# A change to a kernel

A Trainium2 kernel in raw Bass. Each change is traced through the code before it is run; then its result is given, and at the end why.

## The inputs

The reference program's inputs, by name, type and shape:

~~~text
x: float32 [8, 512, 256]
ctx_1024: float32 [8, 512, 256]
L0_xattn_Wq: float32 [256, 256]
L0_xattn_bq: float32 [256]
L0_xattn_Wk: float32 [256, 256]
L0_xattn_bk: float32 [256]
L0_xattn_Wv: float32 [256, 256]
L0_xattn_bv: float32 [256]
L0_xattn_Wo: float32 [256, 256]
L0_xattn_bo: float32 [256]
L0_ffn_W1: float32 [8, 1024, 256]
L0_ffn_b1: float32 [8, 1024]
L0_ffn_W2: float32 [8, 256, 1024]
L0_ffn_b2: float32 [8, 256]
~~~

## The kernel

This version passes the check below. Parts that the changes do not touch are left out, as marked.

~~~python
from contextlib import ExitStack
import concourse.bass as bass
from concourse import mybir
F32 = mybir.dt.float32
F32R = mybir.dt.float32r
ALU = mybir.AluOpType
ACT = mybir.ActivationFunctionType
AX = mybir.AxisListType
P = 128
B = 8
S = 512
D = 256
H = 16
HD = D // H
INTER = 1024
C = S // P
F = D // P
OC = INTER // P
QUADS = H // 4
UNITS = QUADS * 16
LEAD = 24
EPS = 1e-5
SCALE = float(HD) ** -0.5
# ... lines 24 to 29 stand in the diff
        def sb(name, shape, dt=F32):
            return stack.enter_context(nc.sbuf_tensor(name, shape, dt))
        def pb(name):
            return stack.enter_context(nc.psum_tensor(name, [P, S], F32))
        def sem(name):
            return stack.enter_context(nc.semaphore(name))
        ident = sb("ident", [P, P])
        ones = sb("ones", [P, P])
        half_lo = sb("half_lo", [P, 1])
        half_hi = sb("half_hi", [P, 1])
        neg_half = sb("neg_half", [P, C])
        wq_in = sb("wq_in", [P, F, D])
        wq = sb("wq", [P, F, D])
        wk = sb("wk", [P, F, D])
        wv = sb("wv", [P, F, D])
        wo = sb("wo", [P, F, D])
        bq_in = sb("bq_in", [P, 2])
        bqk = sb("bqk", [P, 2, 2])
        bv_all = sb("bv_all", [P, 2, D])
        bo_all = sb("bo_all", [P, D])
        x_in = sb("x_in", [P, C, D])
        x_bo_next = sb("x_bo_next", [P, C, D])
        x_bo = sb("x_bo", [P, C, D])
        ctx_in = sb("ctx_in", [P, F, S])
        normed = sb("normed", [P, C, D])
        normedT = sb("normedT", [P, F, S])
        stats = [sb(f"stats{i}", [P, C, 6]) for i in range(2)]
# ... lines 57 to 62 stand in the diff
        ks = sb("ks", [P, H, S], F32R)
        v_nat = sb("v_nat", [P, C, D])
        vs = sb("vs", [P, C, H, 32])
        neg_max = sb("neg_max", [P, 2, 16])
        max_hi = sb("max_hi", [16, P], F32R)
        max_lo = sb("max_lo", [16, P], F32R)
        probs = [sb(f"probs{i}", [P, 4, S]) for i in range(2)]
# ... lines 70 to 77 stand in the diff
        y_b = sb("y_b", [P, C, D])
        res = sb("res", [P, C, D])
        w1_in = sb("w1_in", [P, OC, D])
        w2_in = sb("w2_in", [P, OC, D])
        b1_in = sb("b1_in", [P, OC])
        b2_in = sb("b2_in", [1, D])
# ... lines 84 to 101 stand in the diff
        nat_done = sem("nat_done")
        pv_done = sem("pv_done")
        maxT_done = sem("maxT_done")
        xT_done = sem("xT_done")
        qk_done = sem("qk_done")
        v_done = sem("v_done")
        wo_done = sem("wo_done")
        b2_done = sem("b2_done")
        yT_done = sem("yT_done")
        z_done = sem("z_done")
        w21_done = sem("w21_done")
        exp_done = sem("exp_done")
        xT_ready = sem("xT_ready")
# ... lines 115 to 120 stand in the diff
        lo_ready = sem("lo_ready")
        maxhi_ready = sem("maxhi_ready")
# ... lines 123 to 138 stand in the diff
        yb_ready = sem("yb_ready")
        b2_step = sem("b2_step")
# ... lines 141 to 147 stand in the diff
        def wait_apart(eng, s, value):
            wait(eng, s, value)
            if not isinstance(value, int):
                eng.sem_inc(passed[eng.engine], 1)
# ... lines 152 to 160 left out
        def _(sp):
            def load_x(b):
                sp.dma_start(x_in[:, :, :], x[b].rearrange("(p c) d -> p c d", c=C)).then_inc(x_loaded, 16)
            def load_ctx(b):
                sp.dma_start(ctx_in[:, :, :], ctxT[b].rearrange("f p s -> p f s")).then_inc(ctx_loaded, 16)
            def load_ffn(b):
                sp.dma_start(w1_in[:, :, :], w1[b].rearrange("(p o) d -> p o d", o=OC)).then_inc(ffn_loaded, 16)
                sp.dma_start(w2_in[:, :, :], w2T[b].rearrange("(p o) d -> p o d", o=OC)).then_inc(ffn_loaded, 16)
                sp.dma_start(b1_in[:, :], b1[b].rearrange("(p o) -> p o", o=OC)).then_inc(ffn_loaded, 16)
                sp.dma_start(b2_in[:, :], b2[b].rearrange("(a d) -> a d", a=1)).then_inc(ffn_loaded, 16)
            def stack_quad(b, g):
                wait_apart(sp, lo_ready, 4 * b + 2 * (g // 2) + 2)
                wait_apart(sp, st_done, UNITS * (b - 1) + 16 * g + 16)
                rows = slice(64 * (g % 2), 64 * (g % 2) + 64)
                for s, halves in enumerate(SLOTS):
                    for which, dst in ((0, qs), (1, ks)):
                        src = (hi, lo)[halves[which]]
                        sp.dma_start(dst[16 * s:16 * s + 16, 4 * g:4 * g + 4, :].bitcast(F32),
                                     src[rows, which, g // 2, :].bitcast(F32)).then_inc(stacked[g], 16)
            def store_max(b, g):
                wait_apart(sp, max_ready, 4 * b + g + 1)
                wait_apart(sp, st_done, UNITS * (b - 1) + 16 * g + 16)
                for r, src in enumerate((max_hi, max_lo)):
                    dst = qs[MROW + r:MROW + r + 1, 4 * g:4 * g + 4, :].bitcast(F32)
                    sp.dma_start(dst.rearrange("a h (c t) -> a (h c) t", c=C),
                                 src[:, :].bitcast(F32)).then_inc(max_rows, 16)
            def store_out(b, half):
# ... lines 188 to 205 stand in the diff
                    load_x(b + 2)
# ... lines 207 to 243 stand in the diff
        @block.tensor
        def _(pe):
            mm = nc.tensor.matmul
            def nat(b, n):
                g, j, c = n // 16, n % 16 // 4, n % 4
# ... lines 249 to 256 stand in the diff
                h = 4 * g + j
                if u % 16 == 0:
                    wait(pe, max_rows, 32 * (4 * b + g + 1))
                wait(pe, exp_done, UNITS * b + u - 1)
                mm(st_bank[u % 2][:, :], ks[0:KS, h, kc * P:(kc + 1) * P], qs[0:KS, h, :],
                   start=True, stop=True).then_inc(st_done, 1)
            def pv(b, n):
# ... lines 264 to 276 stand in the diff
            def transposeT(bank, f, done):
                for c in range(C):
                    last = nc.tensor.transpose(misc[bank][:, c * P:(c + 1) * P],
                                               normed[:, c, f * P:(f + 1) * P], ident[:, :])
                last.then_inc(done, 1)
            def xT(b, f, bank):
                wait(pe, norm_ready[0], 4 * b + 4)
                transposeT(bank, f, xT_done)
            def yT(b, f, bank):
                wait(pe, norm_ready[1], 4 * b + 4)
                transposeT(bank, f, yT_done)
            def maxT(b, g, bank):
                wait(pe, max_done, UNITS * b + 16 * g + 16)
                nc.tensor.transpose(misc[bank][0:16, 0:P], neg_max[:, g % 2, :],
                                    ident[:, :]).then_inc(maxT_done, 1)
            def qk(b, i, bank, f):
                which, m = i % 2, i // 2
                if which == 0:
                    wait(pe, xT_ready, 2 * b + 2)
                src, w = (normedT, wq) if which == 0 else (ctx_in, wk)
                last = mm(misc[bank][:, :], w[:, f, m * P:(m + 1) * P], src[:, f, :],
                          start=(f == 0), stop=(f == F - 1))
                if f == F - 1:
                    last.then_inc(qk_done, 1)
            def v(b, c, bank):
                if c == 0:
                    wait(pe, ctx_loaded, 16 * (b + 1))
                for f in range(F):
                    last = mm(misc[bank][:, (c % 2) * D:(c % 2 + 1) * D], ctx_in[:, f, c * P:(c + 1) * P],
# ... lines 306 to 308 left out
            def wo_(b, c, bank):
                if c == 0:
                    wait(pe, attn_ready, 2 * b + 2)
                for f in range(F):
                    last = mm(misc[bank][:, (c % 2) * D:(c % 2 + 1) * D], attnT[:, f, c * P:(c + 1) * P],
                              wo[:, f, :], start=(f == 0), stop=(f == F - 1))
                if c % 2:
                    last.then_inc(wo_done, 1)
# ... lines 317 to 319 left out
            def z(b, c, bank):
                if c == 0:
                    wait(pe, yT_ready, 2 * b + 2)
                    wait(pe, w21_ready, b + 1)
                for f in range(F):
                    last = mm(misc[bank][:, (c % 2) * D:(c % 2 + 1) * D], normedT[:, f, c * P:(c + 1) * P],
                              w21[:, f, :], start=(f == 0), stop=(f == F - 1))
                if c % 2:
                    last.then_inc(z_done, 1)
            def w21_part(b, n, bank):
# ... lines 330 to 332 left out
                last = mm(misc[bank][:, f * D:(f + 1) * D], w1_in[:, o, f * P:(f + 1) * P], w2_in[:, o, :],
# ... lines 334 to 336 left out
            def jobs(b, u, post, prep):
# ... lines 338 to 347 left out
                if u == 10:
                    wait(pe, v_ready, 2 * b + 3 if prep else 0)
                    wait(pe, w21_ready, b)
                    maxT(b, 1, 0)
                if prep:
                    if u == 11:
                        wait(pe, v_ready, 2 * b + 4)
                        xT(b + 1, 0, 1)
# ... lines 356 to 408 stand in the diff
                    maxT(b, 3, 1)
                if u == 43:
                    wait(pe, out_ready, 2 * b if post else 0)
                    wait(pe, lo_ready, 4 * b + 8 if prep else 0)
                if 43 <= u < 59:
                    w21_part(b, u - 43, 0)
                if u == 59 and prep:
                    wait(pe, max_ready, 4 * b + 4)
                    maxT(b + 1, 0, 1)
            def turn(b, post, prep, load):
                for u in range(UNITS):
                    st(b, u)
                    n = u + LEAD
                    if n < UNITS:
                        nat(b, n)
                    elif prep:
                        nat(b + 1, n - UNITS)
                    if u % 4 == 2:
                        if u > 4:
                            pv(b, u // 4 - 1)
                        elif post:
# ... lines 430 to 450 stand in the diff
                    pe.wait_ge(v_ready, 2)
                    maxT(0, 0, 1)
            turns(pe, turn)
            pv(LAST, 15)
            pe.wait_ge(max_ready, 4 * B)
            wo_(LAST, 0, 1)
            wo_(LAST, 1, 1)
            pe.wait_ge(w21_ready, B)
            wo_(LAST, 2, 0)
            wo_(LAST, 3, 0)
            pe.wait_ge(y_ready, 2 * B)
            b2sum(LAST, 0)
            yT(LAST, 0, 1)
            pe.wait_ge(b2_ready, B)
            yT(LAST, 1, 0)
            for c in range(C):
                z(LAST, c, 1 - c // 2)
        @block.scalar
        def _(act):
            def exp(b, u):
                kc, j = u // 4, u % 4
# ... lines 472 to 474 left out
                act.activation(probs[kc % 2][:, j, :], st_bank[u % 2][:, :], ACT.Exp).then_inc(exp_done, 1)
            def xT_copy(b, f, bank):
                wait(act, xT_done, 2 * b + f + 1)
                wait(act, z_done, 2 * (b - 2))
                wait(act, qk_done, 4 * (b - 1) + 3)
                act.activation(normedT[:, f, :], misc[bank][:, :], ACT.Copy).then_inc(xT_ready, 1)
            def yT_copy(b, f, bank, prep):
                wait(act, yT_done, 2 * b + f + 1)
                wait(act, qk_done, 4 * (b + 2) + 3 if prep else 0)
                wait(act, z_done, 2 * b)
                act.activation(normedT[:, f, :], misc[bank][:, :], ACT.Copy).then_inc(yT_ready, 1)
            def hi_half(b, i, bank):
                which, m = i % 2, i // 2
                wait(act, qk_done, 4 * b + i + 1)
                for g in (2 * m, 2 * m + 1):
                    wait(act, stacked[g], 128 * b)
                act.activation(hi[:, which, m, :], misc[bank][:, :], ACT.Identity,
                               bias=bqk[:, which, m:m + 1]).then_inc(hi_ready, 1)
# ... lines 493 to 503 stand in the diff
                act.activation(b2_all[:, :], misc[0][:, 0:D], ACT.Copy).then_inc(b2_ready, 1)
            def w21_copy(b):
                wait(act, w21_done, b + 1)
                wait(act, z_done, 2 * b)
                act.activation(w21[:, :, :], misc[0][:, :].rearrange("p (f d) -> p f d", f=F),
                               ACT.Copy).then_inc(w21_ready, 1)
# ... lines 510 to 544 stand in the diff
        def _(dve):
            def row_max(b, n):
                g = n // 16
# ... lines 548 to 554 stand in the diff
                wait(dve, max_rows, 32 * (4 * b + g))
                dve.tensor_copy(max_hi[:, :], misc[bank][0:16, 0:P]).then_inc(maxhi_ready, 1)
                wait(dve, maxhi_ready, 4 * b + g + 1)
                dve.tensor_tensor(max_lo[:, :], misc[bank][0:16, 0:P], max_hi[:, :].bitcast(F32),
                                  ALU.subtract).then_inc(max_ready, 1)
            def statistics(which, b, src, c0, c1):
                wait(dve, aggr_done[which], 4 * b)
                for c in range(c0, c1):
                    dve.bn_stats(stats[which][:, c, :], src[:, c, :]).then_inc(stat_done[which], 1)
            def aggregate(which, b):
                wait(dve, stat_done[which], 4 * b + 4)
# ... lines 566 to 577 stand in the diff
                dve.scalar_tensor_tensor(lo[:, which, m, :], misc[bank][:, :], bqk[:, which, m:m + 1],
                                         hi[:, which, m, :].bitcast(F32), ALU.add,
                                         ALU.subtract).then_inc(lo_ready, 1)
            def v_copy(b, half, bank):
                wait(dve, v_done, 2 * b + half + 1)
                wait(dve, v_stacked, 4 * b)
                dve.tensor_tensor(v_nat[:, 2 * half:2 * half + 2, :],
                                  misc[bank][:, :].rearrange("p (c d) -> p c d", c=2), bv_all[:, :, :],
                                  ALU.add).then_inc(v_ready, 1)
            def odd_quad(b, pair):
                n = 2 * b + pair
# ... lines 589 to 606 stand in the diff
                wait(dve, yb_ready, b)
                wait(dve, norm_ready[1], 4 * b)
                dve.tensor_tensor(y[:, 2 * half:2 * half + 2, :],
                                  misc[bank][:, :].rearrange("p (c d) -> p c d", c=2),
                                  x_bo[:, 2 * half:2 * half + 2, :], ALU.add).then_inc(y_ready, 1)
                wait(dve, y_ready, 2 * b + half + 1)
                statistics(1, b, y, 2 * half, 2 * half + 2)
            def out_half(b, half, bank):
                wait(dve, z_done, 2 * b + half + 1)
                wait(dve, yb_ready, b + 1)
                wait(dve, stored, 32 * b)
                dve.tensor_tensor(res[:, 2 * half:2 * half + 2, :],
                                  misc[bank][:, :].rearrange("p (c d) -> p c d", c=2),
                                  y_b[:, 2 * half:2 * half + 2, :], ALU.add).then_inc(out_ready, 1)
            def turn(b, post, prep, load):
                for u in range(UNITS):
                    n = u + LEAD
                    if n < UNITS:
                        row_max(b, n)
                    elif prep:
                        row_max(b + 1, n - UNITS)
                    if prep:
                        if u in (0, 1):
                            if u == 0:
                                wait(dve, x_loaded, 16 * (b + 2))
# ... lines 632 to 675 stand in the diff
                        max_halves(b + 1, 0, 1)
            dve.memset(ones[:, :], 1.0).then_inc(dve_set, 1)
            dve.wait_ge(pool_set, 3)
            halves = ident[:, :].rearrange("p (j h d) -> p h j d", j=4, h=2)
            dve.tensor_reduce(half_lo[:, :], halves[:, 0], AX.XY, ALU.add).then_inc(dve_set, 1)
            dve.tensor_reduce(half_hi[:, :], halves[:, 1], AX.XY, ALU.add).then_inc(dve_set, 1)
# ... lines 682 to 697 stand in the diff
                row_max(0, n)
                if n == 19:
# ... lines 700 to 712 stand in the diff
        def _(pool):
            def inverse_root(which, b):
# ... lines 715 to 724 stand in the diff
                at = 16 * (g % 2)
                pool.tensor_copy(vs[:, :, 4 * g:4 * g + 4, at:at + 16],
                                 v_nat[:, :, 64 * g:64 * g + 64].rearrange("p c (h d) -> p c h d", h=4))\
# ... lines 728 to 734 stand in the diff
            def keep_next(b):
                wait(pool, x_loaded, 16 * (b + 1))
                wait(pool, xbo_ready, b)
                for c in range(C):
                    last = pool.tensor_tensor(x_bo_next[:, c, :], x_in[:, c, :], bo_all[:, :], ALU.add)
                last.then_inc(xbo_next_ready, 1)
            def keep(b):
                wait(pool, xbo_next_ready, b + 1)
                wait_apart(pool, y_ready, 2 * b)
                pool.tensor_copy(x_bo[:, :, :], x_bo_next[:, :, :]).then_inc(xbo_ready, 1)
            def add_b2(b):
                wait(pool, y_ready, 2 * b + 2)
                wait(pool, b2_ready, b + 1)
                wait(pool, out_ready, 2 * b)
                for c in range(C):
                    last = pool.tensor_tensor(y_b[:, c, :], y[:, c, :], b2_all[:, :], ALU.add)
                last.then_inc(yb_ready, 1)
            def b2_parts(b):
                wait(pool, ffn_loaded, 64 * (b + 1))
                wait(pool, b2_done, b)
                pool.tensor_tensor(b2_part[:, :, :], w2_in[:, :, :], b1_in[:, :].unsqueeze(2).to_broadcast([P, OC, D]),
                                   ALU.mult).then_inc(b2_step, 1)
                for k, width in enumerate((4, 2, 1)):
                    wait(pool, b2_step, 4 * b + k + 1)
                    pool.tensor_tensor(b2_part[:, 0:width, :], b2_part[:, 0:width, :],
                                       b2_part[:, width:2 * width, :], ALU.add).then_inc(b2_step, 1)
                wait(pool, b2_step, 4 * b + 4)
                pool.tensor_tensor(b2_part[0:1, 0, :], b2_part[0:1, 0, :], b2_in[:, :],
                                   ALU.add).then_inc(b2_part_ready, 1)
            def turn(b, post, prep, load):
                if prep:
                    inverse_root(0, b + 1)
# ... lines 767 to 781 stand in the diff
                    v_stack(b + 1, 2)
# ... lines 783 to 785 left out
            pool.affine_select(out=ident[:, :], in_=ident[:, :], compare_op=ALU.not_equal, fill=1.0, base=0,
# ... lines 787 to 794 stand in the diff
            turns(pool, turn)
            divide(LAST, 1)
            inverse_root(1, LAST)
            add_b2(LAST)
def kernel(**inputs):
# ... lines 800 to 803 left out
    def by_quad(w):
        return w.reshape((2, 2, 4, HD) + w.shape[1:]).swapaxes(2, 3).reshape(w.shape)
    wo_rows = a["L0_xattn_Wo"].T.reshape(2, 2, 4, HD, D).transpose(0, 2, 1, 3, 4).reshape(D, D)
    arrays = {
        "x": a["x"],
        "ctxT": a["ctx_1024"].transpose(0, 2, 1).reshape(B, F, P, S),
# ... lines 810 to 830 left out
~~~

## The check

Each version is built for the chip and then run in the instruction-level simulator with its race detector on. The run must end, and the outputs must be finite and agree with the reference within bounds. A version can fail by a data race, a semaphore race, a deadlock, NaN or inf, wrong values, a read of memory that it has not written, or a refusal by the build. The simulator fills memory that was never written with NaN and refuses most reads of bytes that still belong to an earlier tile.

## Change 1, to the kernel above

~~~diff
--- before.py
+++ after.py
@@ -24,6 +24,7 @@
 SLOTS = ((0, 0), (1, 0), (0, 1), (1, 1))
 ZROW, MROW = 64, 96
 KN, KS = MROW, MROW + 2
+NATS = 3
 LAST = B - 1
 def xattn_ffn(nc, x, ctxT, wqT, bq, wkT, bk, wvT, bv, woT, bo, w1, b1, w2T, b2, out):
     with ExitStack() as stack:
@@ -57,6 +58,7 @@
         mean_var = [sb(f"mean_var{i}", [P, C, 2]) for i in range(2)]
         var_eps = [sb(f"var_eps{i}", [P, C]) for i in range(2)]
         rstd = [sb(f"rstd{i}", [P, C]) for i in range(2)]
+        shift = [sb(f"shift{i}", [P, C]) for i in range(2)]
         hi = sb("hi", [P, 2, 2, S], F32R)
         lo = sb("lo", [P, 2, 2, S], F32R)
         qs = sb("qs", [P, H, S], F32R)
@@ -70,8 +72,9 @@
         even_ctx = sb("even_ctx", [P, S])
         even_sum = sb("even_sum", [P, S])
         pair_ctx = sb("pair_ctx", [P, S])
-        pair_sum = sb("pair_sum", [P, S])
-        sum_here = sb("sum_here", [P, S])
+        odd_sum = sb("odd_sum", [P, S])
+        sums = sb("sums", [P, 32])
+        inv_small = sb("inv_small", [P, 32])
         inv_sum = sb("inv_sum", [P, S])
         attnT = sb("attnT", [P, 2, S])
         y = sb("y", [P, C, D])
@@ -84,18 +87,24 @@
         b2_part = sb("b2_part", [P, OC, D])
         b2_all = sb("b2_all", [P, D])
         w21 = sb("w21", [P, F, D])
+        inv_dram = nc.dram_tensor("inv_dram", (4, 2, S), F32, kind="Internal").ap()
         st_bank = [pb("st0"), pb("st1")]
-        nat_bank = [pb("nat0"), pb("nat1")]
-        pv_bank = [pb("pv0"), pb("pv1")]
+        nat_bank = [pb(f"nat{i}") for i in range(NATS)]
+        pv_bank = pb("pv")
         misc = [pb("misc0"), pb("misc1")]
+        const_qk = sem("const_qk")
         const_in = sem("const_in")
         x_loaded = sem("x_loaded")
         ctx_loaded = sem("ctx_loaded")
         ffn_loaded = sem("ffn_loaded")
         stacked = [sem(f"stacked{g}") for g in range(QUADS)]
         max_rows = sem("max_rows")
+        sums_in = sem("sums_in")
+        inv_saved = sem("inv_saved")
+        inv_ready = sem("inv_ready")
         stored = sem("stored")
         pool_set = sem("pool_set")
+        rows_set = sem("rows_set")
         dve_set = sem("dve_set")
         act_set = sem("act_set")
         st_done = sem("st_done")
@@ -115,6 +124,7 @@
         yT_ready = sem("yT_ready")
         hi_ready = sem("hi_ready")
         even_out = sem("even_out")
+        odd_copied = sem("odd_copied")
         b2_ready = sem("b2_ready")
         w21_ready = sem("w21_ready")
         max_done = sem("max_done")
@@ -123,16 +133,15 @@
         max_ready = sem("max_ready")
         v_ready = sem("v_ready")
         odd_out = sem("odd_out")
-        sum_ready = sem("sum_ready")
+        recip_ready = sem("recip_ready")
         y_ready = sem("y_ready")
         out_ready = sem("out_ready")
         stat_done = [sem("xstat_done"), sem("ystat_done")]
         aggr_done = [sem("xaggr_done"), sem("yaggr_done")]
-        eps_done = [sem("xeps_done"), sem("yeps_done")]
+        root_step = [sem("xroot_step"), sem("yroot_step")]
         rstd_ready = [sem("xrstd_ready"), sem("yrstd_ready")]
         norm_ready = [sem("xnorm_ready"), sem("ynorm_ready")]
         v_stacked = sem("v_stacked")
-        inv_ready = sem("inv_ready")
         attn_ready = sem("attn_ready")
         xbo_next_ready = sem("xbo_next_ready")
         xbo_ready = sem("xbo_ready")
@@ -141,7 +150,8 @@
         b2_part_ready = sem("b2_part_ready")
         passed = {e.engine: sem(f"passed_{n}") for e, n in
                   ((nc.sync, "sp"), (nc.vector, "dve"), (nc.gpsimd, "pool"))}
-        CONSTS = 9 * 16
+        CONSTS_QK = 4 * 16
+        CONSTS = 5 * 16
         def wait(eng, s, value):
             if not (isinstance(value, int) and value <= 0):
                 eng.wait_ge(s, value)
@@ -188,18 +198,50 @@
                 wait_apart(sp, out_ready, 2 * b + half + 1)
                 sp.dma_start(out[b].rearrange("(p c) d -> p c d", c=C)[:, 2 * half:2 * half + 2, :],
                              res[:, 2 * half:2 * half + 2, :]).then_inc(stored, 16)
+            def gather_sums(b, pair):
+                n = 2 * b + pair
+                wait_apart(sp, even_out, 2 * n + 2)
+                wait_apart(sp, odd_copied, n + 1)
+                wait_apart(sp, recip_ready, n)
+                sp.dma_start(sums[0:64, :], even_sum[16:P:32, :]).then_inc(sums_in, 16)
+                sp.dma_start(sums[64:P, :], odd_sum[0:P:32, :]).then_inc(sums_in, 16)
+            def save_inverse(b, pair):
+                n = 2 * b + pair
+                wait_apart(sp, recip_ready, n + 1)
+                wait_apart(sp, inv_ready, 16 * n)
+                for t in range(2):
+                    sp.dma_start(inv_dram[:, t, :].rearrange("j (k i) -> j k i", i=32),
+                                 inv_small[64 * t:64 * t + 64, :]).then_inc(inv_saved, 16)
+            def spread_inverse(b, pair):
+                n = 2 * b + pair
+                wait_apart(sp, inv_saved, 32 * n + 32)
+                wait_apart(sp, attn_ready, n)
+                sp.dma_start(inv_sum[:, :],
+                             inv_dram.rearrange("j t s -> (j t) s").unsqueeze(1).to_broadcast([8, HD, S]))\
+                    .then_inc(inv_ready, 16)
             def turn(b, post, prep, load):
                 if post:
                     stack_quad(b, 3)
+                    gather_sums(b - 1, 1)
                     wait_apart(sp, w21_done, b)
                     wait_apart(sp, b2_part_ready, b)
                     load_ffn(b)
+                    save_inverse(b - 1, 1)
                 store_max(b, 1)
+                if post:
+                    spread_inverse(b - 1, 1)
                 if prep:
                     stack_quad(b + 1, 0)
                 store_max(b, 2)
                 if prep:
                     stack_quad(b + 1, 1)
+                gather_sums(b, 0)
+                if post:
+                    store_out(b - 1, 0)
+                    store_out(b - 1, 1)
+                save_inverse(b, 0)
+                spread_inverse(b, 0)
+                store_max(b, 3)
                 if load:
                     wait_apart(sp, norm_ready[0], 4 * (b + 2))
                     wait_apart(sp, xbo_next_ready, b + 2)
@@ -207,37 +249,34 @@
                     wait_apart(sp, v_done, 2 * (b + 2))
                     wait_apart(sp, qk_done, 4 * (b + 2))
                     load_ctx(b + 2)
-                if post:
-                    store_out(b - 1, 0)
-                    store_out(b - 1, 1)
-                store_max(b, 3)
                 if prep:
                     stack_quad(b + 1, 2)
                     store_max(b + 1, 0)
             load_x(0)
-            sp.dma_start(wq_in[:, :, :], wqT.rearrange("(f p) d -> p f d", p=P)).then_inc(const_in, 16)
-            sp.dma_start(bq_in[:, :], bq).then_inc(const_in, 16)
             load_ctx(0)
-            sp.dma_start(wk[:, :, :], wkT.rearrange("(f p) d -> p f d", p=P)).then_inc(const_in, 16)
-            sp.dma_start(bqk[:, 1, :], bk).then_inc(const_in, 16)
+            sp.dma_start(wq_in[:, :, :], wqT.rearrange("(f p) d -> p f d", p=P)).then_inc(const_qk, 16)
+            sp.dma_start(bq_in[:, :], bq).then_inc(const_qk, 16)
+            sp.dma_start(wk[:, :, :], wkT.rearrange("(f p) d -> p f d", p=P)).then_inc(const_qk, 16)
+            sp.dma_start(bqk[:, 1, :], bk).then_inc(const_qk, 16)
             sp.dma_start(wv[:, :, :], wvT.rearrange("(f p) d -> p f d", p=P)).then_inc(const_in, 16)
             for i in range(2):
                 sp.dma_start(bv_all[:, i, :], bv.partition_broadcast(P)).then_inc(const_in, 16)
             sp.dma_start(bo_all[:, :], bo.partition_broadcast(P)).then_inc(const_in, 16)
             sp.dma_start(wo[:, :, :], woT.rearrange("(f p) d -> p f d", p=P)).then_inc(const_in, 16)
-            load_ffn(0)
-            sp.wait_ge(dve_set, 8)
             for g in range(QUADS):
                 stack_quad(0, g)
-                if g == 0:
-                    sp.wait_ge(norm_ready[0], 4)
-                    sp.wait_ge(xbo_next_ready, 1)
-                    load_x(1)
-                    sp.wait_ge(v_done, 2)
-                    sp.wait_ge(qk_done, 4)
-                    load_ctx(1)
+            sp.wait_ge(norm_ready[0], 4)
+            sp.wait_ge(xbo_next_ready, 1)
+            load_x(1)
+            sp.wait_ge(v_done, 2)
+            sp.wait_ge(qk_done, 4)
+            load_ctx(1)
             store_max(0, 0)
+            load_ffn(0)
             turns(sp, turn)
+            gather_sums(LAST, 1)
+            save_inverse(LAST, 1)
+            spread_inverse(LAST, 1)
             store_out(LAST, 0)
             store_out(LAST, 1)
             sp.wait_ge(stored, 32 * B)
@@ -249,8 +288,8 @@
                 h = 4 * g + j
                 if n % 16 == 0:
                     wait(pe, stacked[g], 128 * (b + 1))
-                wait(pe, max_done, UNITS * b + n - 1)
-                mm(nat_bank[n % 2][:, :], qs[0:KN, h, c * P:(c + 1) * P], ks[0:KN, h, :],
+                wait(pe, max_done, UNITS * b + (0, -2, -1)[n] if n < NATS else UNITS * b + n - 2)
+                mm(nat_bank[n % NATS][:, :], qs[0:KN, h, c * P:(c + 1) * P], ks[0:KN, h, :],
                    start=True, stop=True).then_inc(nat_done, 1)
             def st(b, u):
                 g, kc, j = u // 16, u % 16 // 4, u % 4
@@ -264,13 +303,15 @@
                 g, kc = n // 4, n % 4
                 if kc == 0:
                     wait(pe, v_stacked, 4 * b + g + 1)
-                    if g % 2 == 0:
-                        wait(pe, even_out, 2 * (2 * b + g // 2))
+                    pair = 2 * b + g // 2
+                    if g % 2:
+                        wait(pe, even_out, 2 * pair + 2)
                     else:
-                        wait(pe, odd_out, 2 * (2 * b + g // 2))
+                        wait(pe, odd_out, pair)
+                        wait(pe, odd_copied, pair)
                 wait(pe, exp_done, UNITS * b + 4 * n + 4)
                 for j in range(4):
-                    last = mm(pv_bank[g % 2][32 * j:32 * j + 32, :], vs[:, kc, 4 * g + j, :],
+                    last = mm(pv_bank[32 * j:32 * j + 32, :], vs[:, kc, 4 * g + j, :],
                               probs[n % 2][:, j, :], start=(kc == 0), stop=(kc == 3),
                               tile_position=(0, 32 * j), skip_group_check=True)
                 last.then_inc(pv_done, 1)
@@ -356,53 +397,39 @@
                     if u == 12:
                         wait(pe, max_ready, 4 * b + 2)
                         xT(b + 1, 1, 0)
+                    if 14 <= u < 22:
+                        i, f = (u - 14) // 2, u % 2
+                        if i >= 2 and f == 0:
+                            wait(pe, lo_ready, 4 * b + i + 3)
+                        qk(b + 1, i, 1 - i % 2, f)
                 if post:
-                    if u == 14:
-                        wait(pe, xT_ready, 2 * b + 3 if prep else 0)
+                    if u == 22:
+                        wait(pe, lo_ready, 4 * b + 7 if prep else 0)
                         wait(pe, max_ready, 4 * b + 1)
-                    if u in (14, 15):
-                        wo_(b - 1, u - 14, 1)
-                    if u == 16:
-                        wait(pe, xT_ready, 2 * b + 4 if prep else 0)
+                    if u in (22, 23):
+                        wo_(b - 1, u - 22, 1)
+                    if u == 24:
+                        wait(pe, lo_ready, 4 * b + 8 if prep else 0)
                         wait(pe, max_ready, 4 * b + 2)
-                    if u in (16, 17):
-                        wo_(b - 1, u - 14, 0)
-                if prep:
-                    if u == 18:
-                        wait(pe, y_ready, 2 * b - 1 if post else 0)
-                    if u in (18, 19):
-                        qk(b + 1, 0, 1, u - 18)
-                    if u == 20:
-                        wait(pe, y_ready, 2 * b if post else 0)
-                    if u in (20, 21):
-                        qk(b + 1, 1, 0, u - 20)
-                    if u == 22:
-                        wait(pe, lo_ready, 4 * b + 5)
-                    if u in (22, 23):
-                        qk(b + 1, 2, 1, u - 22)
-                    if u == 24:
-                        wait(pe, lo_ready, 4 * b + 6)
                     if u in (24, 25):
-                        qk(b + 1, 3, 0, u - 24)
+                        wo_(b - 1, u - 22, 0)
                 if u == 26:
                     wait(pe, lo_ready, 4 * b + 7 if prep else 0)
                     wait(pe, y_ready, 2 * b - 1 if post else 0)
                     maxT(b, 2, 1)
                 if post:
                     if u == 28:
-                        wait(pe, lo_ready, 4 * b + 8 if prep else 0)
                         wait(pe, y_ready, 2 * b)
                         b2sum(b - 1, 0)
-                    if u == 30:
+                    if u == 33:
                         wait(pe, max_ready, 4 * b + 3)
                         yT(b - 1, 0, 1)
-                    if u == 31:
+                    if u == 34:
                         wait(pe, b2_ready, b)
                         yT(b - 1, 1, 0)
-                    if u in (33, 34):
-                        z(b - 1, u - 33, 1)
-                    if u in (35, 36):
-                        z(b - 1, u - 33, 0)
+                    if 36 <= u < 40:
+                        c = u - 36
+                        z(b - 1, c, 1 - c // 2)
                 if u == 42:
                     wait(pe, out_ready, 2 * b - 1 if post else 0)
                     wait(pe, max_ready, 4 * b + 3)
@@ -430,21 +457,23 @@
                             pv(b - 1, 15)
                     jobs(b, u, post, prep)
             pe.wait_ge(pool_set, 3)
-            pe.wait_ge(dve_set, 8)
-            pe.wait_ge(act_set, 2)
             xT(0, 0, 1)
             xT(0, 1, 0)
-            pe.wait_ge(const_in, CONSTS)
+            pe.wait_ge(act_set, 2)
+            pe.wait_ge(const_qk, CONSTS_QK)
             pe.wait_ge(ctx_loaded, 16)
             for i, bank in enumerate((1, 0, 1, 0)):
                 if i >= 2:
                     pe.wait_ge(lo_ready, i - 1)
                 for f in range(F):
                     qk(0, i, bank, f)
+            pe.wait_ge(const_in, CONSTS)
             for c in range(C):
                 if c % 2 == 0:
                     pe.wait_ge(lo_ready, 4 if c == 0 else 3)
                 v(0, c, c // 2)
+            pe.wait_ge(rows_set, 4)
+            pe.wait_ge(dve_set, 3)
             for n in range(LEAD):
                 nat(0, n)
                 if n == 18:
@@ -493,11 +522,21 @@
             def even_quad(b, pair):
                 n = 2 * b + pair
                 wait(act, pv_done, 16 * b + 8 * pair + 4)
-                wait(act, odd_out, 2 * n)
-                act.activation(even_ctx[:, :], pv_bank[0][:, :], ACT.Copy,
+                wait(act, odd_out, n)
+                wait(act, sums_in, 32 * n)
+                act.activation(even_ctx[:, :], pv_bank[:, :], ACT.Copy,
                                scale=half_lo[:, 0:1]).then_inc(even_out, 1)
-                act.activation(even_sum[:, :], pv_bank[0][:, :], ACT.Copy,
-                               scale=half_hi[:, 0:1]).then_inc(even_out, 1)
+                act.activation(even_sum[:, :], pv_bank[:, :], ACT.Copy).then_inc(even_out, 1)
+            def odd_quad(b, pair):
+                n = 2 * b + pair
+                wait(act, pv_done, 16 * b + 8 * pair + 8)
+                wait(act, sums_in, 32 * n)
+                act.activation(odd_sum[:, :], pv_bank[:, :], ACT.Copy).then_inc(odd_copied, 1)
+            def normalise(which, b, src, c0, c1):
+                wait(act, rstd_ready[which], b + 1)
+                for c in range(c0, c1):
+                    act.activation(normed[:, c, :], src[:, c, :], ACT.Identity, bias=shift[which][:, c:c + 1],
+                                   scale=rstd[which][:, c:c + 1]).then_inc(norm_ready[which], 1)
             def b2_copy(b):
                 wait(act, b2_done, b + 1)
                 wait(act, yb_ready, b)
@@ -510,35 +549,53 @@
             def turn(b, post, prep, load):
                 for u in range(UNITS):
                     exp(b, u)
+                    if post and u == 3:
+                        odd_quad(b - 1, 1)
                     if prep:
-                        if u == 12:
-                            xT_copy(b + 1, 0, 1)
-                        if u == 13:
-                            xT_copy(b + 1, 1, 0)
-                        if u in (20, 22, 24, 26):
-                            i = (u - 20) // 2
+                        if u == 7:
+                            wait(act, xT_done, 2 * (b + 1))
+                            wait(act, yT_done, 2 * (b - 1) if post else 0)
+                        if u in (7, 8):
+                            normalise(0, b + 1, x_in, 2 * (u - 7), 2 * (u - 7) + 2)
+                        if u in (12, 13):
+                            f = u - 12
+                            xT_copy(b + 1, f, 1 - f)
+                        if u in (16, 18, 20, 22):
+                            i = (u - 16) // 2
                             hi_half(b + 1, i, 1 - i % 2)
-                    if u in (20, 52):
+                    if u in (19, 51):
                         even_quad(b, u // 32)
                     if post:
                         if u == 29:
                             b2_copy(b - 1)
+                        if u == 31:
+                            wait(act, xT_done, 2 * (b + 2) if prep else 0)
+                            wait(act, yT_done, 2 * (b - 1))
                         if u in (31, 32):
-                            f = u - 31
+                            normalise(1, b - 1, y, 2 * (u - 31), 2 * (u - 31) + 2)
+                        if u in (34, 35):
+                            f = u - 34
                             yT_copy(b - 1, f, 1 - f, prep)
+                    if u == 35:
+                        odd_quad(b, 0)
                     if u == 60:
                         w21_copy(b)
-            act.wait_ge(const_in, CONSTS)
+            act.wait_ge(const_qk, CONSTS_QK)
             act.activation(wq[:, :, :], wq_in[:, :, :], ACT.Copy, scale=SCALE).then_inc(act_set, 1)
             act.activation(bqk[:, 0, :], bq_in[:, :], ACT.Copy, scale=SCALE).then_inc(act_set, 1)
+            act.wait_ge(x_loaded, 16)
+            normalise(0, 0, x_in, 0, C)
             xT_copy(0, 0, 1)
             xT_copy(0, 1, 0)
             act.wait_ge(act_set, 2)
-            act.wait_ge(dve_set, 8)
+            act.wait_ge(dve_set, 3)
             for i in range(4):
                 hi_half(0, i, 1 - i % 2)
             turns(act, turn)
+            odd_quad(LAST, 1)
             b2_copy(LAST)
+            act.wait_ge(yT_done, 2 * LAST)
+            normalise(1, LAST, y, 0, C)
             yT_copy(LAST, 0, 1, False)
             yT_copy(LAST, 1, 0, False)
         @block.vector
@@ -548,7 +605,7 @@
                 wait(dve, nat_done, UNITS * b + n + 1)
                 if n % 16 == 0:
                     wait(dve, maxT_done, 4 * b + g - 1)
-                dve.tensor_reduce(neg_max[:, g % 2, n % 16:n % 16 + 1], nat_bank[n % 2][:, :], AX.X, ALU.max,
+                dve.tensor_reduce(neg_max[:, g % 2, n % 16:n % 16 + 1], nat_bank[n % NATS][:, :], AX.X, ALU.max,
                                   negate=True).then_inc(max_done, 1)
             def max_halves(b, g, bank):
                 wait(dve, maxT_done, 4 * b + g + 1)
@@ -566,12 +623,6 @@
                 wait_apart(dve, norm_ready[which], 4 * b)
                 for c in range(C):
                     dve.bn_aggr(mean_var[which][:, c, :], stats[which][:, c, :]).then_inc(aggr_done[which], 1)
-            def normalise(which, b, src, c0, c1):
-                wait(dve, rstd_ready[which], b + 1)
-                for c in range(c0, c1):
-                    dve.tensor_scalar(normed[:, c, :], src[:, c, :], mean_var[which][:, c, 0:1],
-                                      rstd[which][:, c:c + 1], ALU.subtract,
-                                      ALU.mult).then_inc(norm_ready[which], 1)
             def lo_half(b, i, bank):
                 which, m = i % 2, i // 2
                 wait(dve, hi_ready, 4 * b + i + 1)
@@ -589,18 +640,13 @@
                 wait(dve, pv_done, 16 * b + 8 * pair + 8)
                 wait(dve, even_out, 2 * n + 2)
                 wait(dve, attn_ready, n)
-                dve.scalar_tensor_tensor(pair_ctx[:, :], pv_bank[1][:, :], half_hi[:, 0:1], even_ctx[:, :],
+                dve.scalar_tensor_tensor(pair_ctx[:, :], pv_bank[:, :], half_hi[:, 0:1], even_ctx[:, :],
                                          ALU.mult, ALU.add).then_inc(odd_out, 1)
-                dve.scalar_tensor_tensor(pair_sum[:, :], pv_bank[1][:, :], half_lo[:, 0:1], even_sum[:, :],
-                                         ALU.mult, ALU.add).then_inc(odd_out, 1)
-                wait_apart(dve, odd_out, 2 * n + 2)
-                dve.stream_shuffle(sum_here[:, :], pair_sum[:, :],
-                                   [(i + 16) % 32 for i in range(32)]).then_inc(sum_ready, 1)
-            def invert(b, pair, c):
+            def invert(b, pair):
                 n = 2 * b + pair
-                if c == 0:
-                    wait_apart(dve, sum_ready, n + 1)
-                dve.reciprocal(inv_sum[:, c * P:(c + 1) * P], sum_here[:, c * P:(c + 1) * P]).then_inc(inv_ready, 1)
+                wait_apart(dve, sums_in, 32 * n + 32)
+                wait_apart(dve, inv_saved, 32 * n)
+                dve.reciprocal(inv_small[:, :], sums[:, :]).then_inc(recip_ready, 1)
             def y_half(b, half, bank):
                 wait(dve, wo_done, 2 * b + half + 1)
                 wait(dve, xbo_ready, b + 1)
@@ -632,44 +678,34 @@
                             statistics(0, b + 1, x_in, 2 * u, 2 * u + 2)
                         if u == 2:
                             aggregate(0, b + 1)
-                    if post and u == 4:
-                        odd_quad(b - 1, 1)
-                    if post and 5 <= u < 9:
-                        invert(b - 1, 1, u - 5)
-                    if prep:
-                        if u == 7:
-                            wait(dve, xT_done, 2 * (b + 1))
-                            wait(dve, yT_done, 2 * (b - 1) if post else 0)
-                        if u in (7, 8):
-                            normalise(0, b + 1, x_in, 2 * (u - 7), 2 * (u - 7) + 2)
-                        if u in (9, 10):
-                            v_copy(b + 1, u - 9, u - 9)
+                    if post:
+                        if u == 3:
+                            odd_quad(b - 1, 1)
+                        if u == 10:
+                            invert(b - 1, 1)
+                    if prep and u in (8, 10):
+                        half = (u - 8) // 2
+                        v_copy(b + 1, half, half)
                     if u == 11:
                         max_halves(b, 1, 0)
-                    if post:
-                        if u in (16, 18):
-                            half = (u - 16) // 2
-                            y_half(b - 1, half, 1 - half)
-                        if u == 19:
-                            aggregate(1, b - 1)
-                    if prep and u in (20, 22, 24, 26):
-                        i = (u - 20) // 2
+                    if prep and u in (16, 18, 20, 22):
+                        i = (u - 16) // 2
                         lo_half(b + 1, i, 1 - i % 2)
                     if post:
-                        if u == 25:
-                            wait(dve, xT_done, 2 * (b + 2) if prep else 0)
-                            wait(dve, yT_done, 2 * (b - 1))
-                        if u in (25, 26):
-                            normalise(1, b - 1, y, 2 * (u - 25), 2 * (u - 25) + 2)
-                    if u == 27:
+                        if u in (24, 26):
+                            half = (u - 24) // 2
+                            y_half(b - 1, half, 1 - half)
+                        if u == 27:
+                            aggregate(1, b - 1)
+                    if u == 28:
                         max_halves(b, 2, 1)
-                    if post and u in (35, 37):
-                        half = (u - 35) // 2
+                    if u == 35:
+                        odd_quad(b, 0)
+                    if post and u in (38, 40):
+                        half = (u - 38) // 2
                         out_half(b - 1, half, 1 - half)
-                    if u == 36:
-                        odd_quad(b, 0)
-                    if 37 <= u < 41:
-                        invert(b, 0, u - 37)
+                    if u == 41:
+                        invert(b, 0)
                     if u == 43:
                         max_halves(b, 3, 1)
                     if u == 60 and prep:
@@ -682,16 +718,11 @@
             dve.wait_ge(x_loaded, 16)
             statistics(0, 0, x_in, 0, 4)
             aggregate(0, 0)
-            normalise(0, 0, x_in, 0, 4)
-            dve.memset(qs[ZROW:MROW, :, :].bitcast(F32), 0.0).then_inc(dve_set, 1)
-            dve.memset(ks[ZROW:MROW, :, :].bitcast(F32), 0.0).then_inc(dve_set, 1)
-            dve.memset(ks[MROW:KS, :, :].bitcast(F32), 1.0).then_inc(dve_set, 1)
-            dve.memset(vs[:, :, :, :], 1.0).then_inc(dve_set, 1)
-            dve.memset(b2_all[:, :], 0.0).then_inc(dve_set, 1)
             dve.wait_ge(act_set, 2)
-            dve.wait_ge(const_in, CONSTS)
+            dve.wait_ge(const_qk, CONSTS_QK)
             for i in range(4):
                 lo_half(0, i, 1 - i % 2)
+            dve.wait_ge(const_in, CONSTS)
             v_copy(0, 0, 0)
             v_copy(0, 1, 1)
             for n in range(LEAD):
@@ -700,13 +731,10 @@
                     max_halves(0, 0, 1)
             turns(dve, turn)
             odd_quad(LAST, 1)
-            for c in range(C):
-                invert(LAST, 1, c)
+            invert(LAST, 1)
             y_half(LAST, 0, 1)
             y_half(LAST, 1, 0)
             aggregate(1, LAST)
-            dve.wait_ge(yT_done, 2 * LAST)
-            normalise(1, LAST, y, 0, 4)
             out_half(LAST, 0, 1)
             out_half(LAST, 1, 0)
         @block.gpsimd
@@ -715,10 +743,16 @@
                 wait(pool, aggr_done[which], 4 * b + 4)
                 wait_apart(pool, norm_ready[which], 4 * b)
                 pool.tensor_scalar(var_eps[which][:, :], mean_var[which][:, :, 1], EPS, None,
-                                   ALU.add).then_inc(eps_done[which], 1)
-                wait(pool, eps_done[which], b + 1)
+                                   ALU.add).then_inc(root_step[which], 1)
+                wait(pool, root_step[which], 3 * b + 1)
                 pool.tensor_tensor(rstd[which][:, :], var_eps[which][:, :], neg_half[:, :],
-                                   ALU.pow).then_inc(rstd_ready[which], 1)
+                                   ALU.pow).then_inc(root_step[which], 1)
+                wait(pool, root_step[which], 3 * b + 2)
+                pool.tensor_tensor(shift[which][:, :], mean_var[which][:, :, 0], rstd[which][:, :],
+                                   ALU.mult).then_inc(root_step[which], 1)
+                wait_apart(pool, root_step[which], 3 * b + 3)
+                pool.tensor_scalar(shift[which][:, :], shift[which][:, :], -1.0, None,
+                                   ALU.mult).then_inc(rstd_ready[which], 1)
             def v_stack(b, g):
                 wait(pool, v_ready, 2 * b + 2)
                 wait_apart(pool, pv_done, 16 * (b - 1) + 4 * g + 4)
@@ -728,7 +762,8 @@
                     .then_inc(v_stacked, 1)
             def divide(b, pair):
                 n = 2 * b + pair
-                wait(pool, inv_ready, 4 * n + 4)
+                wait(pool, inv_ready, 16 * n + 16)
+                wait(pool, odd_out, n + 1)
                 wait(pool, wo_done, 2 * b)
                 pool.tensor_tensor(attnT[:, pair, :], pair_ctx[:, :], inv_sum[:, :],
                                    ALU.mult).then_inc(attn_ready, 1)
@@ -767,15 +802,15 @@
                 if post:
                     v_stack(b, 3)
                     divide(b - 1, 1)
+                if prep:
+                    v_stack(b + 1, 0)
+                if post:
                     inverse_root(1, b - 1)
+                    add_b2(b - 1)
                 keep(b)
                 if prep:
+                    v_stack(b + 1, 1)
                     keep_next(b + 1)
-                    v_stack(b + 1, 0)
-                if post:
-                    add_b2(b - 1)
-                if prep:
-                    v_stack(b + 1, 1)
                 divide(b, 0)
                 b2_parts(b)
                 if prep:
@@ -787,8 +822,15 @@
                                pattern=[[-1, P]], channel_multiplier=1).then_inc(pool_set, 1)
             pool.wait_ge(pool_set, 3)
             inverse_root(0, 0)
+            pool.memset(vs[:, :, :, :], 1.0).then_inc(rows_set, 1)
+            pool.wait_ge(rows_set, 1)
+            pool.memset(qs[ZROW:MROW, :, :].bitcast(F32), 0.0).then_inc(rows_set, 1)
+            pool.wait_ge(rows_set, 2)
+            pool.memset(ks[ZROW:MROW, :, :].bitcast(F32), 0.0).then_inc(rows_set, 1)
+            pool.wait_ge(rows_set, 3)
+            pool.memset(ks[MROW:KS, :, :].bitcast(F32), 1.0).then_inc(rows_set, 1)
+            pool.wait_ge(rows_set, 4)
             pool.wait_ge(const_in, CONSTS)
-            pool.wait_ge(dve_set, 8)
             keep_next(0)
             for g in range(QUADS):
                 v_stack(0, g)
~~~

### Trace

1. Hunks in order.
- `NATS = 3`; `shift`, `odd_sum`, `sums`, `inv_small` are added; `pair_sum` and `sum_here` go.
- `inv_dram` is added. PSUM becomes st 2, nat 3, pv 1, misc 2.
- Semaphores `const_qk`, `sums_in`, `inv_saved`, `rows_set`, `odd_copied`, `recip_ready`, `root_step` are new. `inv_ready` now counts DMA.
- SP: gather, save and spread of the inverse; stores move; the preamble is reordered.
- PE: three nat banks, one pv bank; `qk` moves to u 14..21, `wo_` to 22..25, `yT` to 33/34, `z` to 36..39.
- ACT: `odd_quad` and `normalise` are added.
- DVE: `normalise`, the sum combination, the shuffle and five memsets go; `invert` works on [128, 32].
- Pool: `shift`, four memsets, new order in `turn`.

2. Space. Eight [P, 512] F32 tensors of 2 KiB fill the 8 banks exactly. SBUF loses two 2 KiB rows, and gains 2 KiB plus 128 + 128 + 32 bytes, so it shrinks.

3. Nat banks. Can `nat` overwrite a bank that is still being read? For n=3 the bank is 0, last read by row_max 0, and the wait is 1. For n=30 the wait is 28, which covers row_max 27. Across batches, 64 % 3 = 1. Thus n=0 (bank 0) follows n=63 and needs 64b, n=1 follows n=61 and needs 64b-2, and n=2 follows n=62 and needs 64b-1. The tuple `(0, -2, -1)[n]` gives exactly these.

4. Removed memsets. Who fills rows 64..97 and `vs`? Pool does, up to `rows_set` 4, and PE waits `pe.wait_ge(rows_set, 4)` before the first `nat`. `v_stack` follows on Pool after the same wait. SP no longer waits for them, but `stack_quad` writes rows 0..63. `store_max` writes `qs` rows 96 and 97, while Pool's `qs` memset ends at row 95. `b2_all` is written whole by `b2_copy` before `add_b2` reads it. `dve_set` now totals 3, which matches its waits.

5. Constants. `const_qk` has four DMAs and a wait of 64; `const_in` has wv, two bv, bo and wo, which is 80. `lo_half` reads `bqk` after `const_qk` and act_set 2. `v_copy` follows `const_in`.

6. Normalisation. (x - m)·r equals r·x + shift with shift = -m·r. `root_step` goes 3b+1, 3b+2, 3b+3, each waited for. `rstd_ready` comes after the negation. For `normed`, x(b+1) at u=7 waits for xT_done 2(b+1) and yT_done 2(b-1). y(b-1) at u=31 waits for xT_done 2(b+2). Every earlier transpose is covered. LAST waits for `yT_done, 2 * LAST`. The next batch's `inverse_root` waits for norm_ready 4b, so `shift` is not replaced early.

7. Misc banks. qk i=0 and i=1 follow xT_ready 2b+4, which frees both banks. i=2 waits for lo_ready 4b+5, and i=3 for 4b+6. `wo_` on bank 1 waits for 4b+7, on bank 0 for 4b+8. maxT(b,2,1) waits for y_ready 2b-1, b2sum for 2b, and yT for max_ready 4b+3 and b2_ready b. These match the preceding readers.

8. Does the sum path compute the right thing? Even quads hold ones at columns 16..31, so the sums lie in rows 16+32j; odd quads hold them in rows 32j. `even_sum[16:P:32]` fills sums rows 16j+k with s = 32k+i, and the odd quad fills the upper 64. `inv_dram[j, t, s]` is then repeated over 16 rows, giving row 32j+16t+d. That matches even context low, odd context high.

9. Orders on that path. gather waits for even_out 2n+2, odd_copied n+1 and recip_ready n. invert waits for sums_in 32n+32 and inv_saved 32n. save waits for recip_ready n+1 and inv_ready 16n. spread waits for inv_saved 32n+32 and attn_ready n. For n=0 the waits are 32, 32 and none; for n=15 they are 512, 512 and attn_ready 15. Both DMAs that share a count must complete before these totals, so partial counts do no harm.

10. Can the turn stop? DVE at u=10 waits for `sums_in`. SP needs only ACT's odd copy of u=3 and earlier work. PE `nat` may run three units past the last row_max, so `z` c=1 at u=37 reaches out_half at u=38. ACT at u=35 needs pv 7 from PE u=34. Pool's v_stack(b+1,0) needs pv 3 of u=18, after divide(b-1,1) has freed `wo_` at u=22. spread(b-1,1) follows store_max(b,1), whose DVE half is at u=11. No cycle appears in the printed lines. The `v` job's unit is left out.

11. The single pv bank. PE's writes: an odd quad starts after even_out 2·pair+2, so ACT's even reads are finished. An even quad waits for odd_out pair and odd_copied pair, so both odd readers are finished. Writer against reader is closed.

12. Reader against reader on that bank. ACT issues `act.activation(odd_sum[:, :], pv_bank[:, :], ACT.Copy)` after pv_done 16b+8·pair+8 and sums_in 32n. DVE issues `dve.scalar_tensor_tensor(pair_ctx[:, :], pv_bank[:, :], ...` after the same pv_done, even_out 2n+2 and attn_ready n. Does any of these contain the other? even_out comes from the earlier even_quad, not from ACT's odd copy. sums_in 32n belongs to pair n-1, and attn_ready n also to earlier pairs. DVE never waits for `odd_copied` n+1, and ACT does not wait for odd_out n+1 before its odd copy. For b=0, pair 0, both stand at u=35 and are released by the same pv_done 8. Each streams 512 columns over all four quadrants, so an overlap is likely.

13. The Trainium skill's PSUM page says that two engines on one bank and quadrant at once raise a collision, ScalarE read with VectorE read included, with wrong data for the readers. Before the change, even reads by ACT and odd reads by DVE were on separate banks, and `lo_half` waits for `hi_ready`. This pair is newly unordered. As plain data it is two reads; only bank rules make it a fault.

14. Weighing. Values, counts, lifetimes and progress close. The remaining place is the pair of odd-quad readers of `pv_bank`, unordered in all 16 pairs and first met in turn 0 at u=35. If the simulator's detector holds reads of a bank against each other, the run should stop there as a bank conflict; if it considers only writes, the version would be expected to pass. The forecast leans to the conflict, with real doubt.

Verdict before the run: it fails with a data race (chance of passing: 45 in 100).

### Result

The version failed with a data race.

~~~text
PsumBankConflict: PSUM bank conflict (core 0): DVE READ(pv) and the earlier Activation READ(pv) both use PSUM bank 5, partitions 0-31, and nothing orders them: the earlier instruction is Activation instruction #61 and engine DVE is only synchronized with Activation instructions through #58.
Prior Instruction I-3372 : ACT Activation wait:S[pv_done]>=8 out=[dt.float32@odd_sum_set:[[512, 128], [1, 512]]] in=[dt.float32@pv_set:[[512, 128], [1, 512]], 0, 1, 0] func=ActivationFunctionType.Copy  update:S[odd_copied]++1
Current Instruction I-4690 : DVE TensorScalarPtr wait:S[even_out]>=2 out=[dt.float32@pair_ctx_set:[[512, 128], [1, 512]]] in=[dt.float32@pv_set:[[512, 128], [1, 512]], dt.float32@half_hi_set:[[1, 128], [1, 1]], dt.float32@even_ctx_set:[[512, 128], [1, 512]]] op0=AluOpType.mult reverse0=False op1=AluOpType.add reverse1=False apply_transpose=False is_tensor_scalar_addr=False is_scalar_tensor_tensor=True is_tensor_tensor_scan=False negate_second_output=False  update:S[odd_out]++1
~~~

## Trying a fix

Step 12 found it. The message's pair is ACT's copy (pv_done 8, updating odd_copied) and DVE's `scalar_tensor_tensor` (even_out 2), both reading bank 5, unordered. A repair needs one edge between them: DVE waiting for odd_copied n+1, which ACT already posts. No other printed bank has such a pair.

~~~diff
--- before.py
+++ after.py
@@ -640,4 +640,5 @@
                 wait(dve, pv_done, 16 * b + 8 * pair + 8)
                 wait(dve, even_out, 2 * n + 2)
+                wait(dve, odd_copied, n + 1)
                 wait(dve, attn_ready, n)
                 dve.scalar_tensor_tensor(pair_ctx[:, :], pv_bank[:, :], half_hi[:, 0:1], even_ctx[:, :],
~~~

Pair n posts `odd_copied` n+1, so DVE reads after ACT in all 16 pairs. The next increment follows sums_in 32(n+1), whose gather waited for n+1, so the count is safe. DVE at u=3 and u=35 now needs ACT's same unit; PE's work up to there needs only earlier DVE units, so no cycle shows. The left-out waits of `exp` and a later fault hidden by this early stop remain the risk. Chance of passing: 82 in 100.

The patched version passed the check.

The run confirms the added wait in the simulator; the patched version was not run on a chip. It cures the fault: DVE's odd read now follows ACT's odd copy in every pair. The forecast names u=3 and u=35; the last pair's readers run after the turns. PE's `wait(pe, odd_copied, pair)` is now implied by its `odd_out` wait.

## Why change 1 failed

The rule that decides the case is in the message and on the Trainium skill's PSUM page: two engines on one bank and quadrant must be ordered, reads against reads included. Before the change the DVE read used `pv_bank[1]` and the ACT copies `pv_bank[0]`, two separate banks. A chip would be harmed where the reads overlap: the page gives a collision error and wrong read data for this pairing.

The trace in hindsight. The forecast of the trace was right, by a narrow lean. Step 12 decided it, and step 13 supplied the read-against-read rule. The result settles the doubt of step 14, whether the checker holds two reads of a bank against each other: it does. Step 10 rests partly on left-out lines, the unit of the `v` job, and says so; the patched version's run ended without a deadlock. That all 16 pairs were unordered follows from the code; the message names one.

To carry over. When a change merges PSUM banks or adds a second engine's read of one, check that any two engines' accesses to the same bank and 32-partition quadrant, two reads included, are ordered, by a direct wait or through a chain of waits; a shared wait on the producer does not order its two readers.
